# A change to a kernel

A Trainium2 kernel in raw Bass. Each change is traced through the code before it is run; then its result is given, and at the end why.

## The inputs

From the reference program:

~~~python
kernel_name = 'mk_gnn_resnorm_d4_gnn_r32_3bca52'
~~~

The reference program's inputs, by name, type and shape:

~~~text
x: float32 [3125, 128]
src: int32 [100000]
dst: int32 [100000]
edge_attr_16: float32 [100000, 16]
edge_attr_32: float32 [100000, 32]
edge_type_9: int32 [100000]
L0_gnn_Wl1: float32 [128, 128]
L0_gnn_bl1: float32 [128]
L0_gnn_Wr1: float32 [128, 128]
L0_gnn_Wl2: float32 [128, 128]
L0_gnn_bl2: float32 [128]
L0_gnn_Wr2: float32 [128, 128]
L1_gnn_W_msg: float32 [128, 128]
L1_gnn_b_msg: float32 [128]
L1_gnn_edge_embed: float32 [9, 128]
L1_gnn_W_ih: float32 [384, 128]
L1_gnn_W_hh: float32 [384, 128]
L1_gnn_b_ih: float32 [384]
L1_gnn_b_hh: float32 [384]
L2_gnn_vn_emb: float32 [1, 128]
L2_gnn_conv_edge_w: float32 [3, 16, 128]
L2_gnn_conv_edge_b: float32 [3, 128]
L2_gnn_conv_w1: float32 [3, 128, 256]
L2_gnn_conv_b1: float32 [3, 256]
L2_gnn_conv_w2: float32 [3, 256, 128]
L2_gnn_conv_b2: float32 [3, 128]
L2_gnn_bn_gamma: float32 [3, 128]
L2_gnn_bn_beta: float32 [3, 128]
L2_gnn_vn_w1: float32 [2, 128, 256]
L2_gnn_vn_b1: float32 [2, 256]
L2_gnn_vn_g1: float32 [2, 256]
L2_gnn_vn_be1: float32 [2, 256]
L2_gnn_vn_w2: float32 [2, 256, 128]
L2_gnn_vn_b2: float32 [2, 128]
L2_gnn_vn_g2: float32 [2, 128]
L2_gnn_vn_be2: float32 [2, 128]
L3_gnn_Wl0: float32 [128, 128]
L3_gnn_bl0: float32 [128]
L3_gnn_Wr0: float32 [128, 128]
L3_gnn_br0: float32 [128]
L3_gnn_We0: float32 [32, 128]
L3_gnn_att0: float32 [4, 32]
L3_gnn_b0: float32 [128]
L3_gnn_g0: float32 [128]
L3_gnn_be0: float32 [128]
L3_gnn_Wl1: float32 [128, 128]
L3_gnn_bl1: float32 [128]
L3_gnn_Wr1: float32 [128, 128]
L3_gnn_br1: float32 [128]
L3_gnn_We1: float32 [32, 128]
L3_gnn_att1: float32 [4, 32]
L3_gnn_b1: float32 [128]
L3_gnn_g1: float32 [128]
L3_gnn_be1: float32 [128]
L3_gnn_Wl2: float32 [128, 128]
L3_gnn_bl2: float32 [128]
L3_gnn_Wr2: float32 [128, 128]
L3_gnn_br2: float32 [128]
L3_gnn_We2: float32 [32, 128]
L3_gnn_att2: float32 [1, 128]
L3_gnn_b2: float32 [128]
L3_gnn_g2: float32 [128]
L3_gnn_be2: float32 [128]
~~~

## The kernel

This version passes the check below. Parts that the changes do not touch are left out, as marked.

~~~python
import concourse.bass as bass
from concourse import mybir
from contextlib import ExitStack
F32, I32 = mybir.dt.float32, mybir.dt.int32
ALU, ACT, AX = mybir.AluOpType, mybir.ActivationFunctionType, mybir.AxisListType
P = 128
D = 128
N, E = 3125, 100000
TILES = -(-N // P)
NP = TILES * P
CH = 4
GE = CH * P
GROUPS = -(-E // GE)
CHUNKS = GROUPS * CH
EP = GROUPS * GE
STEPS = GROUPS + TILES - 1
RING = 8
# ... lines 18 to 24 stand in the diff
EPS = 1e-5
INV = (1.0 + EPS) ** -0.5
# ... lines 27 to 32 stand in the diff
            "L3_gnn_g0", "L3_gnn_be0", "L3_gnn_g1", "L3_gnn_be1"]
VEC_ROWS = (["L0_gnn_bl1", "L0_gnn_bl2", "L3_gnn_g2", "L3_gnn_be2"]
            + [f"L3_gnn_{v}{l}" for l in range(3) for v in ("bl", "br", "att", "b")])
def stages():
    whole = lambda *names: [(*n, False) for n in names]
    pieces = lambda *names: [(*n, True) for n in names]
    def norm(name):
# ... lines 40 to 51 stand in the diff
            yield from norm("sage")
        yield from pieces(("pe", f"sage {l} transpose"), ("act", f"sage {l} transposed"))
# ... lines 54 to 82 left out
ORDER = list(stages())
ENGINE = {name: engine for engine, name, _ in ORDER}
TURNS = {name: sum(not s[2] for s in ORDER[:k]) for k, (_, name, _) in enumerate(ORDER)}
PIECES = {name: sum(s[2] for s in ORDER[:k]) for k, (_, name, _) in enumerate(ORDER)}
def build(nc, a, out):
    ctx = ExitStack()
    with ctx:
        def sb(name, shape, dt=F32):
            return ctx.enter_context(nc.sbuf_tensor(name, shape, dt))
        def sem(name):
            return ctx.enter_context(nc.semaphore(name))
        res = sb("res", [P, NP])
        ht = sb("ht", [P, NP])
        agg = sb("agg", [P, NSP * 16])
        hr = sb("hr", [P, NP])
        w1 = sb("w1", [P, NP])
        w2 = sb("w2", [P, NP])
        xrb = sb("xrb", [P, TILES * 3 * D], BF16)
        right_parts = xrb[:, :].rearrange("p (t k f) -> p k t f", k=3, f=D)
        xr = xrb[:, :].bitcast(F32)
        cnt = xr[0:TYPES + 1, :]
        rdeg = sb("rdeg", [P, TILES])
# ... lines 105 to 110 left out
        ident = sb("ident", [P, P])
        identb = sb("identb", [P, P], BF16)
        iota_d = sb("iota_d", [P, P])
        iota_t = sb("iota_t", [P, TYPES])
        iota_s = sb("iota_s", [P, NSP])
        pcol = sb("pcol", [P, 3])
        ones = sb("ones", [P, P])
        selcnt = sb("selcnt", [TYPES + 1, 1])
        ends, endi, past_g = hr[:, 2000:2000 + GROUPS], hr[0:TILES - 1, 2200:2200 + GROUPS].bitcast(I32), \
# ... lines 120 to 125 stand in the diff
        idx_in = xr[:, 0:3 * CHUNKS].bitcast(I32).rearrange("p (k c) -> p k c", k=3)
        packed = w1[:, 0:GROUPS * 16]
        fields = agg
        fview = fields[:, :].rearrange("p (s f c) -> p s f c", f=4, c=CH)
# ... lines 130 to 136 stand in the diff
        need_i = sb("need_i", [1, NSP], I32)
        slot_i = sb("slot_i", [1, NSP], I32)
        RW = CHUNKS // CROWS * P
# ... lines 140 to 150 stand in the diff
        WT = [hr[:, RING * P + i * CH * 132:RING * P + (i + 1) * CH * 132] for i in range(2)]
        spare = [w[:, k * 512:(k + 1) * 512] for w in (w1, w2) for k in range(6)]
        rows = spare[0:RING]
# ... lines 154 to 176 left out
        W = {}
# ... lines 178 to 187 left out
        ps = ctx.enter_context(nc.psum_tensor("ps", [P, 4096], F32))
        def bank(i, n=512, p=P):
# ... lines 190 to 195 stand in the diff
        loaded = sem("loaded")
        lists_in = sem("lists_in")
        stored = sem("stored")
        dlink = sem("dlink")
        alink = sem("alink")
        plink = sem("plink")
        fcopy = sem("fcopy")
        n_loads, n_lists = len(loads) + 1, 6
        gathered = [sem(f"gathered{q}") for q in range(RING)]
# ... lines 205 to 210 stand in the diff
            d["gathered"], d["gathered before"] = gathered, list(before["gathered"])
            if name[:3] == "gat":
                used = [NSG // RING] * RING
            else:
                used = [-(-(GROUPS - q) // RING) for q in range(RING)]
                d["landed"], d["passes before"] = groups_landed, len(EDGES)
            before["gathered"] = [b + 16 * CH * k for b, k in zip(before["gathered"], used)]
            d["listed"], d["listed before"] = lists_made, before["listed"]
            before["listed"] += (GROUPS if "landed" in d else NSG) // 2 + 1
            if rows:
                d["edge_data"], d["rows"], d["rows before"] = edge_rows_in, rows, before["rows"]
                before["rows"] += 16 * rows * NSG // RING
# ... lines 223 to 236 stand in the diff
                eng.wait_ge(turn, TURNS[name])
            if PIECES[name]:
                for p in range(len(COLS)):
                    eng.wait_ge(piece[p], PIECES[name])
        def by_piece(eng, name):
            assert (name, True) in [s[1:] for s in ORDER]
            eng.wait_ge(turn, TURNS[name])
            for p, (c, w) in enumerate(COLS):
                if PIECES[name]:
# ... lines 246 to 252 stand in the diff
        def held(eng, semaphore, value):
            if not (isinstance(value, int) and value < 1):
                eng.wait_ge(semaphore, value)
        def on(s):
            return not isinstance(s, int) or s >= 0
        def walk(eng, body, ahead=0, rounds=1, each_turn=None):
            for s in range(-ahead, PEEL):
                body(s, s % RING)
            span = rounds * RING
            with eng.Fori(0, (STEPS - PEEL) // span) as j:
                if each_turn:
                    each_turn()
                for k in range(PEEL, PEEL + span):
                    body(j * span + k, k % RING)
# ... lines 267 to 272 stand in the diff
            sp.dma_start(endi[:, :], a["dst_ends"].to_broadcast([TILES - 1, GROUPS])).then_inc(lists_in, 16)
            for k, name in enumerate(("dst_cols", "next_cols", "type_cols")):
                sp.dma_start(idx_in[:, k, :], a[name]).then_inc(lists_in, 16)
            sp.dma_start(rows_i[:, :], a["dst_rows"].rearrange("(p k) e -> p (k e)", p=CROWS)).then_inc(lists_in, 16)
# ... lines 277 to 280 left out
            def store(made, x, dst):
                for p, (c, w) in enumerate(COLS):
                    sp.wait_ge(piece[p], PIECES[made] + 1)
                    t = c // P
                    sp.dma_start(dst[t * P:t * P + w].rearrange("(t p) f -> p t f", p=P),
                                 x[:, c:c + w].rearrange("p (t f) -> p t f", f=D)).then_inc(stored, 16)
# ... lines 287 to 298 left out
                        load(j * RING + u, u)
            sp.wait_ge(turn, TURNS["step order"] + 1)
# ... lines 301 to 308 stand in the diff
                    sp.dma_start(ea1[u % 4][0:64, :], a["ea16"][bass.ds(g * 64, 64), :]).then_inc(GIN[l]["edge_data"][u], 16)
                edge_rows(GIN[l], f"gin {l} edges", 4, gin_parts)
            for l in range(3):
                store(f"gat {l} left out", hr, table)
                H = HEADS[l]
# ... lines 314 to 328 left out
        def _(pool):
            n = 0
            def link(ins):
                nonlocal n
                n += 1
                ins.then_inc(plink, 1)
                pool.wait_ge(plink, n)
            for m in (ident, ones, selcnt):
                pool.memset(m[:, :], 0.0 if m is not ones else 1.0).then_inc(plink, 1)
                n += 1
            pool.memset(eps[:, :], EPS)
# ... lines 340 to 346 stand in the diff
            link(pool.affine_select(out=ident[:, :], in_=ident[:, :], compare_op=ALU.not_equal, fill=1.0, base=0,
                                    pattern=[[-1, P]], channel_multiplier=1))
            link(pool.affine_select(out=selcnt[:, :], in_=selcnt[:, :], compare_op=ALU.not_equal, fill=1.0, base=-TYPES,
                                    pattern=[[0, 1]], channel_multiplier=1))
            exact = dict(allow_small_or_imprecise_dtypes=True)
# ... lines 352 to 377 stand in the diff
                    held(pool, S["weighted"], 2 * k + 2 - RING)
                    pool.wait_ge(S["listed"], k + (1 + S["listed before"]))
# ... lines 380 to 382 left out
                def announce(k, slot, S=S):
                    for part in range(2):
                        q = (2 * slot + part) % RING
                        pool.wait_ge(S["gathered"][q], (k * 2 + (part - q)) * (16 * CH // RING)
                                     + (16 * CH + S["gathered before"][q]))
                    pool.sem_inc(S["landed"], 2)
# ... lines 389 to 395 stand in the diff
                    fetch_rows(slot, 0)
                    if not (isinstance(k, int) and k < 1):
                        announce(k - 1, (slot - 1) % RING)
                    fetch_rows(slot, 1)
                pairs, fetch = (NSG // 2, fetch_steps) if attention else (GROUPS // 2, fetch_groups)
# ... lines 401 to 411 stand in the diff
                        fetch(j * RING + k, k % RING)
                pool.wait_ge(S["listed"], pairs + 1 + S["listed before"])
# ... lines 414 to 416 left out
        def _(act):
            n = 0
            def stage(name):
                assert ENGINE[name] == "act"
                begin(act, name)
# ... lines 422 to 424 left out
            def root_of(name):
                for p, _, ts in pieces(name):
                    act.activation(root[:, ts.start:ts.stop], st[:, ts.start:ts.stop, 1], ACT.Sqrt,
                                   bias=eps[:, 0:1]).then_inc(piece[p], 1)
            def out_of_psum(name, dst, func=ACT.Copy, **more):
                for p, cs, _ in pieces(name):
                    if func == ACT.Copy:
                        act.copy(dst[:, cs], ps[:, cs]).then_inc(piece[p], 1)
                    else:
                        act.activation(dst[:, cs], ps[:, cs], func, **more).then_inc(piece[p], 1)
            def order_fields(s):
                g = act.value_load(group_i[0:1, bass.ds(s, 1)], min_val=0, max_val=GROUPS - 1)
                act.copy(fields[:, bass.ds(s * 16, 16)], packed[:, bass.ds(g * 16, 16)]).then_inc(fcopy, 1)
            act.wait_ge(turn, TURNS["step order"])
# ... lines 439 to 464 stand in the diff
                act.activation(w1[:, cs], w1[:, cs], ACT.Tanh, bias=W["col_L1_gnn_b_ih"][:, 2:3]).then_inc(piece[p], 1)
            out_of_psum("gru z gate", w2, ACT.Sigmoid, bias=gbias[:, 1:2])
            root_of("gru norm root")
            out_of_psum("gru transposed", ht, ACT.Identity, bias=vn[:, 0:1])
            for l in range(3):
# ... lines 470 to 477 left out
                if l < 2:
                    stage(f"gin {l} virtual up out")
                    for k in range(2):
                        v = act.activation(vm[:, k:k + 1], ps[:, 512 * k:512 * k + 1], ACT.Relu,
                                           scale=vs1[:, 2 * l + k:2 * l + k + 1], bias=vb1[:, 2 * l + k:2 * l + k + 1])
                    v.then_inc(turn, 1)
                    stage(f"gin {l} virtual down out")
                    act.activation(vt[:, :], ps[:, 0:1], ACT.Relu, scale=vs2[:, l:l + 1],
                                   bias=vb2[:, l:l + 1]).then_inc(turn, 1)
                for k in range(2):
                    out_of_psum(f"gin {l} up {k} out", w2 if k == 0 else hr, ACT.Relu,
                                bias=W["col_L2_gnn_conv_b1"][:, 2 * l + k:2 * l + k + 1])
                out_of_psum(f"gin {l} down out", w1, ACT.Relu if l < 2 else ACT.Identity,
                            scale=bnv[:, 2 * l:2 * l + 1], bias=bnv[:, 2 * l + 1:2 * l + 2])
            root_of("gin norm root")
            for l in range(3):
                H = HEADS[l]
                C = D // H
# ... lines 496 to 539 left out
        def _(pe):
            def stage(name):
                assert ENGINE[name] == "pe"
                begin(pe, name)
# ... lines 544 to 561 left out
            def scatter(s, u, S):
                if not (isinstance(s, int) and s < 2):
                    pe.wait_ge(S["added"], s - 1)
                for c in range(CH):
                    m = pe.matmul(bank(u % 2, P), rows[u][:, c * D:(c + 1) * D], OH[u][:, c * P:(c + 1) * P],
                                  start=(c == 0), stop=(c == CH - 1))
# ... lines 568 to 604 stand in the diff
            features_of("gru hn", (Whh[2], ht))
# ... lines 606 to 609 left out
            for l in range(3):
# ... lines 611 to 620 left out
                def body(s, u, S=S, project=project):
                    project(s + 1, (u + 1) % RING)
                    pe.wait_ge(S["onehot"], s + 1)
                    pe.wait_ge(S["rectified"], s + 1)
                    scatter(s, u, S).then_inc(S["scattered"], 1)
# ... lines 626 to 643 left out
            for l in range(3):
                H = HEADS[l]
                C = D // H
                KH = CH * H
# ... lines 648 to 708 left out
        def _(dve):
            n = 0
            def link(ins):
                nonlocal n
                n += 1
                ins.then_inc(dlink, 1)
                dve.wait_ge(dlink, n)
            def stage(name):
                assert ENGINE[name] == "dve"
                begin(dve, name)
# ... lines 719 to 739 left out
            targets = bank(7, P)
            def one_hot(s, u, S):
                dve.tensor_tensor(OH[u][:, :].rearrange("p (c d) -> p c d", d=P),
                                  dloc[:, bass.ds(s * CH, CH)][:, :, None].to_broadcast([P, CH, P]),
                                  targets[:, None, :].to_broadcast([P, CH, P]), ALU.is_equal).then_inc(S["onehot"], 1)
            def finish(S):
                if "landed" in S:
                    dve.wait_ge(S["landed"], GROUPS * (1 + S["passes before"]))
                for q in range(RING):
                    if "landed" not in S:
                        dve.wait_ge(S["gathered"][q], landed(NSG - RING + q, q, S, "gathered"))
                    if "rows" in S:
                        dve.wait_ge(S["edge_data"][q], landed(NSG - RING + q, q, S, "rows"))
                dve.wait_ge(S["added"], STEPS)
                dve.sem_inc(turn, 1)
            stage("step tables 1")
            dve.wait_ge(lists_in, 16 * n_lists)
            link(dve.tensor_copy(ends[0:TILES - 1, :], endi[:, :]))
# ... lines 758 to 769 stand in the diff
            link(dve.tensor_copy(tile_i[0:1, :], tstep[0:1, :]))
# ... lines 771 to 776 left out
            link(dve.tensor_scalar(taken_i[:, :], taken_g[:, :], 1.0, None, ALU.add))
# ... lines 778 to 784 stand in the diff
            link(dve.tensor_tensor(pk[:, 2], pk[:, 2], pk[:, 1], ALU.not_equal))
            link(dve.tensor_scalar(pk[:, 2], pk[:, 2], pcol[:, 2:3], None, ALU.max))
            dve.tensor_scalar(pk[:, 3], pk[:, 3], 0.0, float(TYPES - 1), ALU.max, ALU.min).then_inc(turn, 1)
            dve.wait_ge(turn, TURNS["step order"])
            def order_fields(s):
                g = dve.value_load(group_i[0:1, bass.ds(s, 1)], min_val=0, max_val=GROUPS - 1)
                dve.tensor_copy(fields[:, bass.ds(s * 16, 16)], packed[:, bass.ds(g * 16, 16)]).then_inc(fcopy, 1)
# ... lines 792 to 804 stand in the diff
            rv, pv = rows_f.rearrange("p (k e) -> p k e", e=P), pen.rearrange("p (k e) -> p k e", e=P)
# ... lines 806 to 818 left out
            for scale, bias, g, b, be in ((vs1, vb1, "vn_g1", "vn_b1", "vn_be1"), (vs2, vb2, "vn_g2", "vn_b2", "vn_be2")):
                link(dve.tensor_scalar(scale[:, :], V[g][:, :], INV, None, ALU.mult))
                link(dve.tensor_tensor(bias[:, :], V[b][:, :], scale[:, :], ALU.mult))
                link(dve.tensor_tensor(bias[:, :], bias[:, :], V[be][:, :], ALU.add))
# ... lines 823 to 860 stand in the diff
                        ins = dve.scalar_tensor_tensor(out=w1[:, cs], in0=ps[:, cs], scalar=rdeg[:, t:t + 1],
                                                       in1=W[f"L0_gnn_bl{l}"][:, :], op0=ALU.mult, op1=ALU.add)
                    ins.then_inc(piece[p], 1)
                for p, cs, _ in pieces(f"sage {l} add"):
                    dve.tensor_tensor(w1[:, cs], w1[:, cs], ps[:, cs], ALU.add).then_inc(piece[p], 1)
            for p, cs, ts in pieces("sage norm stats"):
# ... lines 867 to 874 stand in the diff
            for p, cs, _ in pieces("gru in add"):
                dve.tensor_tensor(w1[:, cs], w1[:, cs], ps[:, cs], ALU.add).then_inc(piece[p], 1)
            for p, cs, _ in pieces("gru state"):
                link(dve.tensor_tensor(hr[:, cs], ht[:, cs], w1[:, cs], ALU.subtract))
                link(dve.tensor_tensor(hr[:, cs], hr[:, cs], w2[:, cs], ALU.mult))
                dve.tensor_tensor(hr[:, cs], hr[:, cs], w1[:, cs], ALU.add).then_inc(piece[p], 1)
# ... lines 881 to 884 left out
            for l in range(3):
# ... lines 886 to 892 left out
                def add_term(s, u, S=S):
                    need = dve.value_load(need_i[0:1, bass.ds(s, 1)], min_val=1, max_val=GROUPS)
                    at = dve.value_load(slot_i[0:1, bass.ds(s, 1)], min_val=0, max_val=(RING - 1) * CH * D)
# ... lines 896 to 901 left out
                def body(s, u, S=S, add_term=add_term):
                    one_hot(s + 1, (u + 1) % RING, S)
                    add_term(s + 1, (u + 1) % RING)
                    add_sums(s, u, S)
# ... lines 906 to 924 left out
            for l in range(3):
                H = HEADS[l]
                C = D // H
                KH = CH * H
# ... lines 929 to 979 left out
                    dve.tensor_tensor(msg[u % 2], G[u][:, :], term[u % 2], ALU.add).then_inc(S["summed"], 1)
# ... lines 981 to 1028 left out
                def body(s, u):
                    for work, k in plan:
                        if on(s + k):
                            work(s + k, (u + k) % RING)
# ... lines 1033 to 1115 left out
~~~

## The check

Each version is built for the chip and then run in the instruction-level simulator with its race detector on. The run must end, and the outputs must be finite and agree with the reference within bounds. A version can fail by a data race, a semaphore race, a deadlock, NaN or inf, wrong values, a read of memory that it has not written, or a refusal by the build. The simulator fills memory that was never written with NaN and refuses most reads of bytes that still belong to an earlier tile.

## Change 1, to the kernel above

~~~diff
--- before.py
+++ after.py
@@ -18,7 +18,7 @@
 PEEL = 12
 NSG = STEPS + 4
 NSP = STEPS + 12
-BF16 = mybir.dt.bfloat16
+BF16, F16 = mybir.dt.bfloat16, mybir.dt.float16
 TYPES = 9
 CROWS = GROUPS // 2
 BIG = 1e30
@@ -27,6 +27,13 @@
 COLS = [(a, min(512, NP - a)) for a in range(0, NP, 512)]
 DVE_SHARE, ACT_SHARE = 72, 96
 AHEAD = 7
+HALF = NP // 2
+CB = 8
+GROUPS_B = CHUNKS // CB
+STEPS_B = GROUPS_B + TILES - 1
+COUNTED = NP + TYPES + 1
+BLOCKS = [range(4 * b, min(4 * b + 4, TILES)) for b in range(-(-TILES // 4))]
+BANKS = len(BLOCKS)
 assert (STEPS - PEEL) % (2 * RING) == 0 and NSG % (2 * RING) == 0 and CHUNKS % CROWS == 0
 VEC_COLS = ["L2_gnn_vn_emb", "L2_gnn_conv_b1", "L2_gnn_conv_b2", "L2_gnn_bn_gamma", "L2_gnn_bn_beta", "L2_gnn_vn_b1",
             "L2_gnn_vn_g1", "L2_gnn_vn_be1", "L2_gnn_vn_b2", "L2_gnn_vn_g2", "L2_gnn_vn_be2", "L1_gnn_b_ih", "L1_gnn_b_hh",
@@ -40,12 +47,11 @@
         return pieces(("dve", f"{name} norm stats"), ("act", f"{name} norm root"), ("dve", f"{name} norm out"))
     yield from whole(("pool", "constants"), ("dve", "step tables 1"), ("pe", "sum of tile ends"),
                      ("dve", "step tables 2"))
+    yield from whole(("dve", "step order"), ("dve", "adjacency"))
     yield from pieces(("pe", "transpose x"), ("act", "x transposed"))
-    yield from whole(("dve", "step order"))
+    yield from whole(("pe", "type counts"), ("act", "type counts out"))
     for l in (1, 2):
         yield from whole(("dve", f"sage {l} edges"))
-        if l == 1:
-            yield from whole(("pe", "degrees"), ("dve", "one over degree"))
         yield from pieces(("pe", f"sage {l} neighbours"), ("dve", f"sage {l} mean"), ("pe", f"sage {l} self"),
                           ("dve", f"sage {l} add"), ("act", f"sage {l} relu"))
         if l == 2:
@@ -120,6 +126,16 @@
             hr[:, 2400:2400 + GROUPS]
         past, gstep = hr[:, 2600:2600 + NSP], hr[:, 2900:2900 + NSP]
         gl = sb("gl", [P, 1])
+        past_b, tstep_b = hr[:, 1100:1100 + STEPS_B], hr[:, 1300:1300 + STEPS_B]
+        gl_b = sb("gl_b", [P, 1])
+        keep = sb("keep", [P, STEPS_B])
+        first_node = sb("first_node", [P, STEPS_B])
+        tile_b = sb("tile_b", [1, STEPS_B], I32)
+        group_b = sb("group_b", [1, STEPS_B], I32)
+        ends_b = sb("ends_b", [TILES - 1, 1], I32)
+        half_b = sb("half_b", [TILES - 1, 1], I32)
+        type_counts = sb("type_counts", [P, TILES * (TYPES + 1)])
+        node_ids = xr[:, NP:NP + HALF].bitcast(F16)
         tstep = sb("tstep", [P, NSP])
         tile_i = sb("tile_i", [1, NSP], I32)
         group_i = sb("group_i", [1, NSP], I32)
@@ -130,7 +146,6 @@
         src_i = sb("src_i", [P, NSP * CH], I32)
         dloc = sb("dloc", [P, NSP * CH])
         last = sb("last", [P, NSP * CH])
-        etype = hr[:, 1024:1024 + NSP * CH]
         src_g = sb("src_g", [P, CHUNKS + 2 * CH], I32)
         taken_g = sb("taken_g", [1, GROUPS])
         taken_i = sb("taken_i", [1, GROUPS], I32)
@@ -140,11 +155,20 @@
         rows_i = hr[0:CROWS, 0:RW].bitcast(I32)
         rows_f = w2[0:CROWS, 0:RW]
         pen = w2[0:CROWS, RW:2 * RW]
-        Gall = sb("gathered_rows", [P, RING * CH * D])
+        arena = sb("rows_and_onehots", [P, 2 * RING * CH * D])
+        Gall = arena[:, 0:RING * CH * D]
         G = [Gall[:, i * CH * D:(i + 1) * CH * D] for i in range(RING)]
-        OH = [sb(f"OH{i}", [P, CH * P]) for i in range(RING)]
+        OH = [arena[:, (RING + i) * CH * P:(RING + i + 1) * CH * P] for i in range(RING)]
         OHB = [sb(f"OHB{i}", [P, CH * P], BF16) for i in range(2)]
-        TOH = [sb(f"TOH{i}", [P, CH, TYPES + 1]) for i in range(2)]
+        TOHB = [sb(f"TOHB{i}", [P, CB, TYPES + 1], BF16) for i in range(2)]
+        local_dst = [sb(f"local_dst{i}", [P, CB]) for i in range(2)]
+        SOH = [x[:, i * HALF:(i + 1) * HALF].bitcast(BF16) for x in (w2, hr, ht, agg) for i in range(2)]
+        OHB8 = [xr[:, i * CB * P // 2:(i + 1) * CB * P // 2].bitcast(BF16) for i in range(2)]
+        far8 = xr[:, CB * P:2 * CB * P]
+        counts = [arena[:, i * COUNTED:(i + 1) * COUNTED] for i in range(2)]
+        by_target = [w1[:, :], w2[:, :]]
+        by_source = [arena[:, 0:NP], arena[:, NP:2 * NP], hr[:, :]]
+        ADJ = [w1[:, :], w2[:, :], arena[:, 0:NP], arena[:, NP:2 * NP]]
         ea1 = [sb(f"ea1{i}", [65, P]) for i in range(4)]
         pn = [sb(f"pn{i}", [16, P]) for i in range(RING)]
         ea4 = [hr[:, i * P:(i + 1) * P] for i in range(RING)]
@@ -190,6 +214,8 @@
             return ps[0:p, 512 * i:512 * i + n]
         turned = bank(0, CH * P // 2).bitcast(BF16)
         table = nc.dram_tensor("node_table", (NP, D), F32, kind="Internal").ap()
+        adjacency = nc.dram_tensor("adjacency", (TILES * P, NP), F32, kind="Internal").ap()
+        adjacency_t = nc.dram_tensor("adjacency_turned", (TILES * P, NP), F32, kind="Internal").ap()
         pen_rows = nc.dram_tensor("penalty_rows", (GROUPS * 16, P), F32, kind="Internal").ap()
         turn = sem("turn")
         piece = [sem(f"piece{p}") for p in range(len(COLS))]
@@ -205,6 +231,15 @@
         edge_rows_in = [sem(f"edge_rows{q}") for q in range(RING)]
         pairs_begun = sem("pairs_begun")
         lists_made, groups_landed = sem("lists_made"), sem("groups_landed")
+        source_onehot, source_used = sem("source_onehot"), sem("source_used")
+        local_targets, far_targets, target_onehot = sem("local_targets"), sem("far_targets"), sem("target_onehot")
+        bank_counted, bank_added, counts_out = sem("bank_counted"), sem("bank_added"), sem("counts_out")
+        blocks_turned, blocks_copied, turned_stored = sem("blocks_turned"), sem("blocks_copied"), sem("turned_stored")
+        counts_in = [sem(f"counts_in{i}") for i in range(len(ADJ))]
+        summed_up, sums_out = sem("summed_up"), sem("sums_out")
+        PARTS = BANKS + 1
+        FLUSH = 32
+        FIRST_IN = [16 * len(range(i, TILES, 2)) if i < 2 else 0 for i in range(len(ADJ))]
         before = dict(rows=0, listed=0, gathered=[0] * RING)
         def sems(name, *kinds, rows=0):
             d = {k: sem(f"{name}_{k}") for k in ("onehot", "scattered", "added", *kinds)}
@@ -223,14 +258,14 @@
             EDGES.append(name)
             return d
         EDGES = []
-        SUM = {p: sems(p, "rows_out") for p in ("sage 1 edges", "sage 2 edges", "gru edges")}
+        SUMS = ("sage 2 edges", "gru edges")
         GIN = [sems(f"gin {l} edges", "projected", "summed", "rectified", rows=1) for l in range(3)]
         GAT = [sems(f"gat {l} edges", "turned", "onehot_t", "projected", "summed", "leaky", "attended", "score",
                     "score_t", "scanned", "scan_back", "seg_rhs", "seg_max", "seg_out", "chunk_max", "step_max",
                     "new_max", "max_drop", "kept",
                     "far", "scale", "max_of_edge", "delta", "fall", "weight", "weighted", "rescaled", rows=2)
                for l in range(3)]
-        ALL = [*SUM.values(), *GIN, *GAT]
+        ALL = [*GIN, *GAT]
         HEADS = [4, 4, 1]
         def begin(eng, name):
             if TURNS[name]:
@@ -246,7 +281,7 @@
                     eng.wait_ge(piece[p], PIECES[name])
                 yield p, slice(c, c + w), range(c // P, (c + w) // P)
         STORES = 16 * 4
-        PASS_TABLES = ("sage 2 edges", "gru edges", *[f"gin {l} edges" for l in range(3)],
+        PASS_TABLES = (*[f"gin {l} edges" for l in range(3)],
                        *[f"gat {l} edges" for l in range(3)])
         IN_TABLE = {name: STORES + 16 * len(COLS) * (k + 1) for k, name in enumerate(PASS_TABLES)}
         block = ctx.enter_context(nc.Block())
@@ -267,6 +302,14 @@
         def landed(s, u, S, what):
             n, before = (CH, S["gathered before"][u]) if what == "gathered" else (S["rows"], S["rows before"])
             return (s - u) * (16 * n // RING) + (16 * n + before)
+        def by_twos(eng, body):
+            for s in range(2):
+                body(s, s)
+            with eng.Fori(1, STEPS_B // 2) as j:
+                for u in range(2):
+                    body(j * 2 + u, u)
+        def columns_of(b):
+            return slice(BLOCKS[b][0] * P, (BLOCKS[b][-1] + 1) * P)
         @block.sync
         def _(sp):
             sp.dma_start(src_g[:, 0:CHUNKS], a["src_cols"]).then_inc(lists_in, 16)
@@ -301,8 +344,34 @@
             pen_dst = pen_rows.rearrange("(p k h c) e -> h p k (c e)", k=2, h=4, c=CH)
             for h in range(4):
                 sp.dma_start(pen_dst[h], pen.rearrange("p (k x) -> p k x", k=2)).then_inc(stored, 16)
-            store("sage 1 relu", hr, table)
-            store("sage norm out", res, table)
+            begin(sp, "adjacency")
+            sp.sem_inc(counts_out, 1)
+            for t in range(TILES):
+                steps, at = STEPS_B, (STEPS_B - 1) % 2 * COUNTED
+                if t < TILES - 1:
+                    steps = sp.value_load(ends_b[t:t + 1, 0:1], min_val=1, max_val=STEPS_B)
+                    at = sp.value_load(half_b[t:t + 1, 0:1], min_val=0, max_val=COUNTED)
+                sp.wait_ge(bank_added, steps * PARTS)
+                sp.wait_ge(counts_out, FLUSH * t + 1)
+                sp.dma_start(adjacency[t * P:(t + 1) * P, :], arena[:, bass.ds(at, NP)]).then_inc(counts_out, 16)
+                sp.dma_start(type_counts[:, t * (TYPES + 1):(t + 1) * (TYPES + 1)],
+                             arena[:, bass.ds(at + NP, TYPES + 1)]).then_inc(counts_out, 16)
+            begin(sp, "sage 1 edges")
+            sp.wait_ge(counts_out, FLUSH * TILES + 1)
+            for t in range(TILES + 1):
+                if t < TILES:
+                    held(sp, blocks_turned, BANKS * (t - 1))
+                    sp.dma_start(by_target[t % 2], adjacency[t * P:(t + 1) * P, :]).then_inc(counts_in[t % 2], 16)
+                if t > 0:
+                    sp.wait_ge(blocks_copied, BANKS * t)
+                    sp.dma_start(adjacency_t[(t - 1) * P:t * P, :], by_source[(t - 1) % 3]).then_inc(turned_stored, 16)
+            sp.wait_ge(turned_stored, 16 * TILES)
+            for k, name in enumerate(SUMS):
+                begin(sp, name)
+                for t in range(TILES):
+                    i = k * TILES + t
+                    held(sp, summed_up, TILES + i - len(ADJ) + 1 if i >= len(ADJ) else 0)
+                    sp.dma_start(ADJ[i % len(ADJ)], adjacency_t[t * P:(t + 1) * P, :]).then_inc(counts_in[i % len(ADJ)], 16)
             for l in range(3):
                 store(f"gin {l} rows out", hr, table)
                 def gin_parts(g, u, l=l):
@@ -340,7 +409,7 @@
             pool.memset(src_g[:, CHUNKS:CHUNKS + 2 * CH], 0).then_inc(plink, 1)
             n += 1
             for i in range(2):
-                pool.memset(TOH[i][:, :, :], 1.0)
+                pool.memset(TOHB[i][:, :, :], 1.0)
             for i in range(4):
                 pool.memset(ea1[i][:, :], 1.0)
             pool.wait_ge(plink, n)
@@ -352,26 +421,27 @@
             pool.iota(iota_d[:, :], [[1, P]], base=0, channel_multiplier=0, **exact)
             pool.iota(iota_t[:, :], [[1, TYPES]], base=0, channel_multiplier=0, **exact)
             pool.iota(iota_s[:, :], [[1, NSP]], base=0, channel_multiplier=0, **exact)
+            pool.iota(node_ids, [[1, NP]], base=-HALF, channel_multiplier=0, **exact)
             pool.iota(pcol[:, 0:1], [[0, 1]], base=0, channel_multiplier=1, **exact)
             pool.iota(pcol[:, 1:2], [[0, 1]], base=P, channel_multiplier=P, **exact).then_inc(turn, 1)
             def order_fields(s):
                 g = pool.value_load(group_i[0:1, bass.ds(s, 1)], min_val=0, max_val=GROUPS - 1)
                 pool.tensor_copy(fields[:, bass.ds(s * 16, 16)], packed[:, bass.ds(g * 16, 16)]).then_inc(fcopy, 1)
+            pool.wait_ge(turn, TURNS["step order"])
+            with pool.Fori(0, (NSP - DVE_SHARE - ACT_SHARE) // 8) as j:
+                for i in range(8):
+                    order_fields(j * 8 + (DVE_SHARE + ACT_SHARE + i))
             for S, name in zip(ALL, EDGES):
-                src = a["x"] if name == "sage 1 edges" else table
                 attention = "rows before" in S and "turned" in S
                 index = src_i if attention else src_g
-                if name == "sage 1 edges":
-                    pool.wait_ge(lists_in, 16 * n_lists)
-                else:
-                    pool.wait_ge(stored, IN_TABLE[name])
+                pool.wait_ge(stored, IN_TABLE[name])
                 def list_rows(k, slot, S=S, index=index):
                     pool.tensor_copy(idx8[slot][:, :], index[:, bass.ds(k * 2 * CH, 2 * CH)]).then_inc(S["listed"], 1)
-                def fetch_rows(slot, part, S=S, src=src):
+                def fetch_rows(slot, part, S=S):
                     for i in range(part * CH, (part + 1) * CH):
                         q = (2 * slot + part) % RING
                         pool.indirect_dma_start(
-                            out=G[q][:, (i % CH) * D:(i % CH + 1) * D], out_offset=None, in_=src[:, :],
+                            out=G[q][:, (i % CH) * D:(i % CH + 1) * D], out_offset=None, in_=table[:, :],
                             in_offset=bass.IndirectOffsetOnAxis(ap=idx8[slot][:, i:i + 1], axis=0),
                         ).then_inc(S["gathered"][q], 16)
                 def fetch_steps(k, slot, S=S, list_rows=list_rows, fetch_rows=fetch_rows):
@@ -389,7 +459,7 @@
                 def fetch_groups(k, slot, S=S, list_rows=list_rows, fetch_rows=fetch_rows, announce=announce):
                     if not (isinstance(k, int) and k < RING // 2):
                         done = pool.value_load(taken_i[0:1, bass.ds(k * 2 + (1 - RING), 1)], min_val=1, max_val=STEPS)
-                        pool.wait_ge(S["summed"] if "summed" in S else S["rows_out"], done)
+                        pool.wait_ge(S["summed"], done)
                         pool.sem_inc(pairs_begun, 1)
                     pool.wait_ge(S["listed"], k + (1 + S["listed before"]))
                     list_rows(k + 1, (slot + 1) % RING)
@@ -401,11 +471,6 @@
                 peeled = RING + pairs % RING
                 list_rows(0, 0)
                 for k in range(peeled):
-                    if name == "sage 1 edges" and k == RING // 2:
-                        pool.wait_ge(turn, TURNS["step order"])
-                        with pool.Fori(0, (NSP - DVE_SHARE - ACT_SHARE) // 8) as j:
-                            for i in range(8):
-                                order_fields(j * 8 + (DVE_SHARE + ACT_SHARE + i))
                     fetch(k, k % RING)
                 with pool.Fori(0, (pairs - peeled) // RING) as j:
                     for k in range(peeled, peeled + RING):
@@ -439,26 +504,36 @@
             with act.Fori(0, ACT_SHARE // 8) as j:
                 for k in range(8):
                     order_fields(j * 8 + (DVE_SHARE + k))
-            def copy_rows(name):
-                S = SUM[name]
-                begin(act, name)
-                def body(s, u):
-                    need = act.value_load(need_i[0:1, bass.ds(s, 1)], min_val=1, max_val=GROUPS)
-                    at = act.value_load(slot_i[0:1, bass.ds(s, 1)], min_val=0, max_val=(RING - 1) * CH * D)
-                    held(act, S["scattered"], s - RING + 1)
-                    act.wait_ge(S["landed"], need + S["passes before"] * GROUPS)
-                    act.copy(rows[u], Gall[:, bass.ds(at, CH * D)]).then_inc(S["rows_out"], 1)
-                walk(act, body)
+            begin(act, "adjacency")
+            def target_onehots(s, u):
+                act.wait_ge(local_targets, s + 1)
+                held(act, target_onehot, s)
+                for c in range(CB):
+                    act.activation(far8[:, c * P:(c + 1) * P], iota_d[:, :], ACT.Abs, scale=-1.0,
+                                   bias=local_dst[u][:, c:c + 1]).then_inc(far_targets, 1)
+                act.wait_ge(far_targets, s * CB + CB)
+                held(act, bank_counted, s * PARTS - PARTS)
+                act.activation(OHB8[u], far8, ACT.Relu, scale=-1.0, bias=1.0).then_inc(target_onehot, 1)
+            by_twos(act, target_onehots)
             out_of_psum("x transposed", ht)
-            act.wait_ge(stored, STORES)
+            begin(act, "type counts out")
+            for c, w in COLS:
+                m = act.copy(cnt[:, c:c + w], ps[0:TYPES + 1, c:c + w])
+            m.then_inc(turn, 1)
+            begin(act, "sage 1 edges")
+            for t in range(TILES):
+                if t >= 3:
+                    act.wait_ge(turned_stored, 16 * (t - 2))
+                    act.wait_ge(summed_up, t - 2)
+                for b in range(BANKS):
+                    act.wait_ge(blocks_turned, BANKS * t + b + 1)
+                    act.copy(by_source[t % 3][:, columns_of(b)], ps[:, columns_of(b)]).then_inc(blocks_copied, 1)
             for l in (1, 2):
-                copy_rows(f"sage {l} edges")
                 for p, cs, _ in pieces(f"sage {l} relu"):
                     act.activation(hr[:, cs], w1[:, cs], ACT.Relu).then_inc(piece[p], 1)
                 if l == 2:
                     root_of("sage norm root")
                 out_of_psum(f"sage {l} transposed", ht)
-            copy_rows("gru edges")
             out_of_psum("gru messages out", w2)
             out_of_psum("gru r gate", w1, ACT.Sigmoid, bias=gbias[:, 0:1])
             for p, cs, _ in pieces("gru n"):
@@ -568,37 +643,68 @@
                 return m
             stage("sum of tile ends")
             pe.matmul(bank(1, GROUPS, 1), ones[0:TILES - 1, 0:1], past_g[0:TILES - 1, :], start=True, stop=True)
+            pe.matmul(bank(2, STEPS_B), ones[0:TILES - 1, :], past_b[0:TILES - 1, :], start=True, stop=True)
             pe.matmul(bank(0, NSP), ones[0:TILES - 1, :], past[0:TILES - 1, :], start=True, stop=True).then_inc(turn, 1)
+            begin(pe, "adjacency")
+            def count_edges(s, u):
+                pe.wait_ge(target_onehot, s + 1)
+                for pair in range(0, CB, 2):
+                    pe.wait_ge(source_onehot, s * CB + (pair + 2))
+                    for b in range(PARTS):
+                        if pair == 0 and not (isinstance(s, int) and s < 1):
+                            pe.wait_ge(bank_added, s * PARTS + (b + 1 - PARTS))
+                        for c in (pair, pair + 1):
+                            to = ps[:, columns_of(b)] if b < BANKS else bank(BANKS, TYPES + 1)
+                            of = SOH[c][:, columns_of(b)] if b < BANKS else TOHB[u][:, c, :]
+                            m = pe.matmul(to, OHB8[u][:, c * P:(c + 1) * P], of, start=(c == 0), stop=(c == CB - 1))
+                        if pair == CB - 2:
+                            m.then_inc(bank_counted, 1)
+                    if pair < CB - 2:
+                        m.then_inc(source_used, 1)
+            by_twos(pe, count_edges)
             pe.wait_ge(loaded, 16 * n_loads)
             transpose_all("transpose x", res)
+            stage("type counts")
+            pe.wait_ge(counts_out, FLUSH * TILES + 1)
+            for t in range(TILES):
+                m = pe.transpose(ps[0:TYPES + 1, t * P:(t + 1) * P],
+                                 type_counts[:, t * (TYPES + 1):(t + 1) * (TYPES + 1)], ident[:, :])
+            m.then_inc(turn, 1)
+            begin(pe, "sage 1 edges")
+            def turn_tile(t):
+                pe.wait_ge(counts_in[t % 2], 16 * (t // 2 + 1))
+                for b in range(BANKS):
+                    if t:
+                        pe.wait_ge(blocks_copied, BANKS * (t - 1) + b + 1)
+                    for j in BLOCKS[b]:
+                        m = pe.transpose(ps[:, j * P:(j + 1) * P], by_target[t % 2][:, j * P:(j + 1) * P], ident[:, :])
+                    m.then_inc(blocks_turned, 1)
+            def sum_tile(to, x, adj):
+                for j in range(TILES):
+                    m = pe.matmul(to, x[:, j * P:(j + 1) * P], adj[:, j * P:(j + 1) * P],
+                                  start=(j == 0), stop=(j == TILES - 1))
+                m.then_inc(summed_up, 1)
+            turn_tile(0)
+            for t in range(TILES):
+                if t + 1 < TILES:
+                    turn_tile(t + 1)
+                pe.wait_ge(blocks_copied, BANKS * (t + 1))
+                held(pe, sums_out, t)
+                sum_tile(bank(BANKS, P), res, by_source[t % 3])
+            def sum_rows(name, x):
+                begin(pe, name)
+                for t in range(TILES):
+                    i = SUMS.index(name) * TILES + t
+                    pe.wait_ge(counts_in[i % len(ADJ)], 16 * (i // len(ADJ) + 1) + FIRST_IN[i % len(ADJ)])
+                    pe.wait_ge(sums_out, TILES + i - 3)
+                    sum_tile(bank(i % 4, P), x, ADJ[i % len(ADJ)])
             for l in (1, 2):
-                S = SUM[f"sage {l} edges"]
-                begin(pe, f"sage {l} edges")
-                def body(s, u, S=S, l=l):
-                    pe.wait_ge(S["rows_out"], s + 1)
-                    pe.wait_ge(S["onehot"], s + 1)
-                    m = scatter(s, u, S)
-                    if l == 1:
-                        for c in range(CH):
-                            m = pe.matmul(bank(2 + u % 2, P, TYPES + 1), TOH[u % 2][:, c, :],
-                                          OH[u][:, c * P:(c + 1) * P], start=(c == 0), stop=(c == CH - 1))
-                    m.then_inc(S["scattered"], 1)
-                walk(pe, body)
-                if l == 1:
-                    stage("degrees")
-                    for t in range(TILES):
-                        m = pe.matmul(ps[:, t:t + 1], cnt[:, t * P:(t + 1) * P], selcnt[:, :], start=True, stop=True)
-                    m.then_inc(turn, 1)
+                if l == 2:
+                    sum_rows("sage 2 edges", hr)
                 rows_of(f"sage {l} neighbours", agg, W[f"L0_gnn_Wl{l}"][:, :])
                 rows_of(f"sage {l} self", ht, W[f"L0_gnn_Wr{l}"][:, :])
                 transpose_all(f"sage {l} transpose", hr if l == 1 else res)
-            S = SUM["gru edges"]
-            begin(pe, "gru edges")
-            def body(s, u):
-                pe.wait_ge(S["rows_out"], s + 1)
-                pe.wait_ge(S["onehot"], s + 1)
-                scatter(s, u, S).then_inc(S["scattered"], 1)
-            walk(pe, body)
+            sum_rows("gru edges", res)
             Wih, Whh = ([W[f"L1_gnn_W_{v}h"][:, k * D:(k + 1) * D] for k in range(3)] for v in "ih")
             features_of("gru messages", (W["L1_gnn_W_msg"][:, :], agg), (W["L1_aug"][:, :], cnt))
             features_of("gru r", (Wih[0], w2), (Whh[0], ht))
@@ -758,12 +864,28 @@
             link(dve.tensor_scalar(pcol[:, 2:3], pcol[:, 0:1], float(P - 1), None, ALU.is_equal))
             link(dve.tensor_scalar(ends[0:TILES - 1, :], ends[0:TILES - 1, :], pcol[0:TILES - 1, 1:2], None, ALU.is_lt))
             link(dve.tensor_reduce(gl[0:TILES - 1, :], ends[0:TILES - 1, :], AX.X, ALU.add))
+            link(dve.tensor_reduce(gl_b[0:TILES - 1, :], ends[0:TILES - 1, :].rearrange("p (g h) -> p h g", h=2)[:, 1],
+                                   AX.X, ALU.add))
+            link(dve.tensor_tensor(gl_b[0:TILES - 1, :], gl_b[0:TILES - 1, :], pcol[0:TILES - 1, 0:1], ALU.add))
+            link(dve.tensor_scalar(past_b[0:TILES - 1, :], iota_s[0:TILES - 1, 0:STEPS_B], gl_b[0:TILES - 1, 0:1], None,
+                                   ALU.is_gt))
+            link(dve.tensor_copy(half_b[:, :], gl_b[0:TILES - 1, :]))
+            link(dve.tensor_scalar(half_b[:, :], half_b[:, :], 1, None, ALU.bitwise_and))
+            link(dve.tensor_scalar(half_b[:, :], half_b[:, :], float(COUNTED), None, ALU.mult))
+            link(dve.tensor_scalar(ends_b[:, :], gl_b[0:TILES - 1, :], 1.0, None, ALU.add))
             link(dve.tensor_scalar(past_g[0:TILES - 1, :], iota_s[0:TILES - 1, 0:GROUPS], gl[0:TILES - 1, 0:1], None,
                                    ALU.is_ge))
             link(dve.tensor_tensor(gl[0:TILES - 1, :], gl[0:TILES - 1, :], pcol[0:TILES - 1, 0:1], ALU.add))
             dve.tensor_scalar(past[0:TILES - 1, :], iota_s[0:TILES - 1, :], gl[0:TILES - 1, 0:1], None,
                               ALU.is_gt).then_inc(turn, 1)
             stage("step tables 2")
+            link(dve.tensor_copy(tstep_b, bank(2, STEPS_B)))
+            link(dve.memset(keep[:, 0:1], 0.0))
+            link(dve.tensor_tensor(keep[:, 1:STEPS_B], tstep_b[:, 1:STEPS_B], tstep_b[:, 0:STEPS_B - 1], ALU.is_equal))
+            link(dve.tensor_scalar(first_node[:, :], tstep_b, float(P), None, ALU.mult))
+            link(dve.tensor_copy(tile_b[0:1, :], tstep_b[0:1, :]))
+            link(dve.tensor_tensor(tstep_b[0:1, :], iota_s[0:1, 0:STEPS_B], tstep_b[0:1, :], ALU.subtract))
+            link(dve.tensor_copy(group_b[0:1, :], tstep_b[0:1, :]))
             link(dve.tensor_copy(tstep[:, :], bank(0, NSP)))
             link(dve.tensor_tensor(gstep[:, :], iota_s[:, :], tstep[:, :], ALU.subtract))
             link(dve.tensor_scalar(gstep[:, :], gstep[:, :], float(GROUPS - 1), None, ALU.min))
@@ -778,7 +900,7 @@
             pk = packed.rearrange("p (g f c) -> p f g c", f=4, c=CH)
             def chunks(x):
                 return x.rearrange("p (g c) -> p g c", c=CH)
-            dve.tensor_copy(pk[:, 0], chunks(src_g[:, 0:CHUNKS]))
+            dve.tensor_scalar(pk[:, 0], chunks(src_g[:, 0:CHUNKS]), float(HALF), None, ALU.subtract)
             dve.tensor_copy(pk[:, 1], chunks(idx_in[:, 0, :]))
             dve.tensor_copy(pk[:, 3], chunks(idx_in[:, 2, :]))
             link(dve.tensor_copy(pk[:, 2], chunks(idx_in[:, 1, :])))
@@ -792,13 +914,11 @@
             with dve.Fori(0, DVE_SHARE // 8) as j:
                 for k in range(8):
                     order_fields(j * 8 + k)
-            link(dve.memset(cnt[:, :], 0.0))
             dve.wait_ge(fcopy, NSP)
             def stepped(x):
                 return x[:, :].rearrange("p (s c) -> p s c", c=CH)
-            dve.tensor_copy(stepped(src_i), fview[:, :, 0])
+            dve.tensor_scalar(stepped(src_i), fview[:, :, 0], float(HALF), None, ALU.add)
             dve.tensor_copy(stepped(last), fview[:, :, 2])
-            dve.tensor_copy(stepped(etype), fview[:, :, 3])
             link(dve.tensor_scalar(tstep[:, :], tstep[:, :], float(P), None, ALU.mult))
             link(dve.tensor_tensor(stepped(dloc), fview[:, :, 1], tstep[:, :, None].to_broadcast([P, NSP, CH]),
                                    ALU.subtract))
@@ -823,38 +943,63 @@
             link(dve.tensor_tensor(gbias[:, :], V_gru[0][:, 0:2], V_gru[1][:, 0:2], ALU.add))
             dve.tensor_copy(identb[:, :], ident[:, :])
             dve.tensor_copy(vn[:, :], V["vn_emb"][:, :]).then_inc(turn, 1)
-            def sum_pass(S, first=False):
-                link(dve.memset(agg[:, 0:NP], 0.0))
-                link(dve.tensor_copy(targets, iota_d[:, :]))
-                def one_hot_all(s, u):
-                    if first:
-                        dve.tensor_tensor(TOH[u % 2][:, :, 0:TYPES],
-                                          etype[:, bass.ds(s * CH, CH)][:, :, None].to_broadcast([P, CH, TYPES]),
-                                          iota_t[:, None, :].to_broadcast([P, CH, TYPES]), ALU.is_equal)
-                    one_hot(s, u, S)
-                one_hot_all(0, 0)
-                def body(s, u):
-                    one_hot_all(s + 1, (u + 1) % RING)
-                    add_sums(s, u, S, first)
-                walk(dve, body)
-                finish(S)
-            def add_sums(s, u, S, first=False):
+            stage("adjacency")
+            dve.wait_ge(stored, STORES)
+            link(dve.memset(counts[1], 0.0))
+            def add_counts(s, u):
+                if not (isinstance(s, int) and s < 1):
+                    done = dve.value_load(tile_b[0:1, bass.ds(s - 1, 1)], min_val=0, max_val=TILES - 1)
+                    dve.wait_ge(counts_out, done * FLUSH + 1)
+                for b in range(PARTS):
+                    cs = columns_of(b) if b < BANKS else slice(NP, COUNTED)
+                    counted = ps[:, cs] if b < BANKS else bank(BANKS, TYPES + 1)
+                    dve.wait_ge(bank_counted, s * PARTS + (b + 1))
+                    dve.scalar_tensor_tensor(out=counts[u][:, cs], in0=counts[1 - u][:, cs], scalar=keep[:, bass.ds(s, 1)],
+                                             in1=counted, op0=ALU.mult, op1=ALU.add).then_inc(bank_added, 1)
+            def source_onehots(s, u):
+                g = dve.value_load(group_b[0:1, bass.ds(s, 1)], min_val=0, max_val=GROUPS_B - 1)
+                lists = packed[:, bass.ds(g * (4 * CB), 4 * CB)].rearrange("p (h f c) -> p h f c", h=2, f=4)
+                held(dve, target_onehot, s - 1)
+                dve.tensor_scalar(local_dst[u][:, :].rearrange("p (h c) -> p h c", h=2), lists[:, :, 1],
+                                  first_node[:, bass.ds(s, 1)], None, ALU.subtract).then_inc(local_targets, 1)
+                held(dve, bank_counted, s * PARTS - PARTS)
+                for h in range(2):
+                    dve.tensor_tensor(TOHB[u][:, h * CH:(h + 1) * CH, 0:TYPES],
+                                      lists[:, h, 3][:, :, None].to_broadcast([P, CH, TYPES]),
+                                      iota_t[:, None, :].to_broadcast([P, CH, TYPES]), ALU.is_equal)
+                for c in range(CB):
+                    if c == CB - 2 and not (isinstance(s, int) and s < 1):
+                        add_counts(s - 1, 1 - u)
+                    if c % 2 == 0 and c < CB - 2:
+                        held(dve, source_used, s * 3 + (c // 2 - 2))
+                    dve.tensor_scalar(SOH[c], node_ids, packed[:, bass.ds(g * (4 * CB) + (c // CH * 16 + c % CH), 1)], None,
+                                      ALU.is_equal).then_inc(source_onehot, 1)
+            by_twos(dve, source_onehots)
+            add_counts(STEPS_B - 1, (STEPS_B - 1) % 2)
+            dve.wait_ge(bank_added, STEPS_B * PARTS)
+            dve.sem_inc(turn, 1)
+            def sums_of(name):
+                stage(name)
+                first = 0 if name not in SUMS else TILES * (1 + SUMS.index(name))
+                for t in range(TILES):
+                    dve.wait_ge(summed_up, first + t + 1)
+                    summed = bank((first + t - TILES) % 4, P) if first else bank(BANKS, P)
+                    dve.tensor_copy(agg[:, t * P:(t + 1) * P], summed).then_inc(sums_out, 1)
+                dve.wait_ge(sums_out, first + TILES)
+                dve.sem_inc(turn, 1)
+            def add_sums(s, u, S):
                 t = dve.value_load(tile_i[0:1, bass.ds(s, 1)], min_val=0, max_val=TILES - 1)
                 if not (isinstance(s, int) and s < 1):
                     dve.wait_ge(S["added"], s)
                 dve.wait_ge(S["scattered"], s + 1)
                 w = agg[:, bass.ds(t * P, P)]
-                if first:
-                    cw = cnt[:, bass.ds(t * P, P)]
-                    dve.tensor_tensor(cw, cw, bank(2 + u % 2, P, TYPES + 1), ALU.add)
                 dve.tensor_tensor(w, w, bank(u % 2, P), ALU.add).then_inc(S["added"], 1)
+            dve.wait_ge(counts_out, FLUSH * TILES + 1)
+            link(dve.tensor_scalar(rdeg[:, :], type_counts[:, :].rearrange("p (t k) -> p t k", k=TYPES + 1)[:, :, TYPES], 1.0,
+                                   None, ALU.max))
+            link(dve.reciprocal(rdeg[:, :], rdeg[:, :]))
             for l in (1, 2):
-                stage(f"sage {l} edges")
-                sum_pass(SUM[f"sage {l} edges"], first=(l == 1))
-                if l == 1:
-                    stage("one over degree")
-                    link(dve.tensor_scalar(rdeg[:, :], ps[:, 0:TILES], 1.0, None, ALU.max))
-                    dve.reciprocal(rdeg[:, :], rdeg[:, :]).then_inc(turn, 1)
+                sums_of(f"sage {l} edges")
                 for p, _, ts in pieces(f"sage {l} mean"):
                     for t in ts:
                         cs = slice(t * D, (t + 1) * D)
@@ -867,8 +1012,7 @@
                 link(dve.tensor_tensor(w1[:, cs], hr[:, cs], res[:, cs], ALU.add))
                 row_stats(p, ts, w1)
             norm_out("sage norm out", res, w1)
-            stage("gru edges")
-            sum_pass(SUM["gru edges"])
+            sums_of("gru edges")
             for p, cs, _ in pieces("gru hn gated"):
                 dve.scalar_tensor_tensor(out=w1[:, cs], in0=ps[:, cs], scalar=V_gru[1][:, 2:3], in1=w1[:, cs],
                                          op0=ALU.add, op1=ALU.mult).then_inc(piece[p], 1)
~~~

### Trace

1. The diff in order.
 - Constants: F16, HALF=NP/2, CB=8, GROUPS_B, STEPS_B, COUNTED=NP+10, BLOCKS, BANKS.
 - Stage order: "adjacency" (dve), "type counts" (pe, act); "degrees" dropped.
 - Buffers: past_b/tstep_b in `hr`; small tables; `node_ids` in `xr`; `arena` replaces Gall and OH; SOH in w2, hr, ht, agg; OHB8 and far8 in `xr`; ADJ, by_target, by_source.
 - DRAM: adjacency, adjacency_t. New semaphores; SUM passes removed.
 - sync: adjacency stores, turn loads and stores, ADJ loads.
 - pool: TOHB memset, iota node_ids, order_fields moved.
 - act: target one-hots, type counts out, by_source copies.
 - pe: count_edges, type counts, turn_tile, sum_tile, sum_rows.
 - dve: step tables, add_counts, source_onehots, sums_of, rdeg.

2. Sizes. TILES=25, NP=3200, HALF=1600. GROUPS=ceil(100000/512)=196, CHUNKS=784, GROUPS_B=98, STEPS_B=122, STEPS=220, NSG=224, NSP=232. BLOCKS: six of 4 tiles and one of 1, so BANKS=7, PARTS=8. Block 6 is columns 3072:3200, bank 6; `bank(BANKS, TYPES+1)` is bank 7. All eight banks are used, each product within one bank. by_twos covers 2+60*2=122: `Fori(1, 61)` gives j=1..60, s=2..121. Correct.

3. Space in `xr`. xrb is 25*3*128=9600 bf16, so xr is 4800 fp32. cnt uses columns 0:3200 of partitions 0..9. node_ids takes 3200:4800 as 3200 fp16. OHB8[0] is 0:512, OHB8[1] 512:1024, far8 1024:2048. idx_in takes 0:2352. These do not meet node_ids. Act starts target one-hots after `begin(act, "adjacency")`, by which idx_in has been read. fp16 holds integers exactly to 2048; ids minus 1600 run -1600..1599. Exact. Sources are shifted likewise and restored by adding HALF for src_i.

4. Does src_i still agree? `pk[:,0]` is src-1600 and `stepped(src_i)` adds 1600; fp32 to I32. Padding sources lie in src_g as values; a padded destination decides whether they count. The padded edges' dst is not shown but old one-hot passes had the same rule (dst outside the tile gives zero). far8 with |dst-local| ≥1 gives relu(1-...)≤0. Correct, provided no fraction.

5. Space growth. arena 8192 fp32 equals Gall+OH: 32 KiB each before and after. Removed TOH 2*4*10*4=320 B; added TOHB 2*160 B, local_dst 64 B, keep and first_node 976 B, tile_b/group_b 976 B, type_counts 1000 B, and small ones padded. Growth is near 3 KiB. The total cannot be formed from printed lines.

6. Arena halves: counts[0] 0:3210, counts[1] 3210:6420; fits 8192. by_source 0:3200, 3200:6400, and hr. ADJ w1, w2, the two arena parts. pen, in w2[0:98, ...], is stored to pen_rows by `stored`; DVE waits `stored >= STORES`=64 before writing SOH in w2. Four transfers of 16: all. Good.

7. The step table. past_b uses `is_gt` of gl_b, gl_b = count of odd groups' ends below the tile's bound plus the tile index. The group end of a pair is ends[odd]. "p (g h) -> p h g" then `[:,1]` gives the odd groups. Number of steps up to tile t's last = gl_b+1, hence last step index gl_b. For old form: past = iota > gl+t. Same shape. ends_b=gl_b+1 and half = (gl_b&1)*3210 matches counts[u] with u = s%2. bitwise_and runs on int32 half_b. The immediate is 1; int in and out. After it, a multiply by 3210.0 on int32 gives 0 or 3210. `ends` is not overwritten between gl and gl_b. For TILES-1=24 the last step 121 gives at=1*3210. GROUPS_B-1=97 + 24=121 bounds.

8. Aliases in `hr`: past_b 1100:1222, tstep_b 1300:1422; ends 2000:2196; endi 2200:2396; past_g 2400:2596; past 2600:2832; gstep 2900:3132. rows_i is hr[0:98, 0:RW], RW=784/98*128=1024. No overlap. tstep_b's row 0 is rewritten after keep and first_node are done. SOH overlaying hr comes after "step order", where rows_i was converted.

9. SOH[6], SOH[7] sit in agg = fields. Fields are read by stepped(...) before the turn for "step order". NP ≤ 3712 columns. `last` use elsewhere is separate. SOH[4..5] in ht: "x transposed" writes ht afterwards. `packed` is w1[:, 0:3136]; SOH avoids w1. Good. res holds x loads, untouched.

10. The stage "adjacency" on DVE: turn is incremented once at the end; TURNS of others begin at the same value. The DVE one-hot loop: at s, c=0,2,4 wait source_used >= 3s+(c/2-2) for c<6. source_used increments per step for pairs 0,2,4 : 3 per step. For c=0 at s the prior use is step s-1 pair 0, which is number 3(s-1)+1=3s-2. c/2-2=-2: matches. c=2: 3s-1, c=4: 3s. c=6: prior use is covered by bank_counted inside add_counts(s-1), which waits for all 8 of step s-1. Also `held(dve, bank_counted, 8s-8)` covers TOHB[u] of s-2, all counted.

11. Can this deadlock? PE at step s, pair 0, part b waits bank_added ≥ 8(s-1)+b+1, i.e. add_counts(s-1), which DVE performs at c==6 of step s. PE at s pair 0 needs source_onehot 8s+2, issued before. At c=0 DVE waits source_used 3s-2, PE step s-1 pair 0: that needed add_counts(s-2), done at step s-1 c=6. Fine. c=4 wait 3s is pair 4 of step s-1, available without c=6 of step s. bank_counted of s-1 needs source_onehot of s-1 all. Runs. target_onehot for s: act waits local_targets s+1, target_onehot ≥ s, bank_counted 8s-8 (step s-2 done). DVE waits target_onehot s-1 for local_dst reuse. No circle.

12. add_counts(s) waits for the store of the half. Step s writes counts[s%2], waiting counts_out ≥ 32*tile(s-1)+1, reading counts[1-u]. Tile t's last step L is stored from half L%2; next write there is L+2, whose tile(L+1) ≥ t+1 → waits 32(t+1)+1, so tile t's stores complete. Step L+1 has tile(L)=t and needs tiles below t stored, fine. Sync's ticks: `sem_inc 1`, then per t waits 32t+1 exactly. Both DMAs of one tile share the semaphore, but 32 more is the full sum. Adequate. Yet every step reads counts[1-u] written by step s-1: is there a DVE wait on bank_added between? In add_counts(s), part b reads counts[1-u][cs] from add_counts(s-1) part b. The wait on bank_counted 8s+b+1 follows PE's wait on bank_added 8(s-1)+b+1 at the same part; the PE increments after it. So ordered through PE.

13. Is keep=0 times counts[1-u] safe? counts[1] is zeroed for s=0. Arena's first read is written. counts[0] written at s=0. Good. The memset is on counts[1] only, linked.

14. bank_added, one wait per tile by sync for `steps * PARTS`: monotone single incrementer. Sync's `at`, AP `arena[:, bass.ds(at, NP)]`: max 3210+3200=6410; at+NP+10=6420. In bounds.

15. One-hot ordering on DVE: TOHB write precedes source_onehot increments, without its own increment. PE waits source_onehot ≥ 8s+2, whose increments are of later DVE instructions. The PSUM page of the Trainium skill says ScalarE and VectorE queues are strict FIFO; a later DVE op's completion then follows earlier ones. Passing one_hot_all did likewise with TOH before one_hot's increment.

16. local_dst → act: local_targets waited. far8 reuse: act writes far8 for s after `held(act, target_onehot, s)`; relu of s-1 done. OHB8 PE reads wait target_onehot. Act reading far8 waits far_targets. bias=1.0 as a float immediate in act.activation Relu: eps was passed as a tile (`bias=eps[:, 0:1]`), gbias too. Whether a float bias is taken is a builder matter; the Trainium skill on ScalarE gives immediates for scale and bias. The same page says that abs appears in every set.

17. Type counts: stages are "transpose x" pieces, "x transposed" pieces, then "type counts". PE begins transpose x after turn from adjacency: PSUM is free as bank_added is complete. ht written by act: SOH in ht finished with PE, via bank_counted. cnt over OHB8: also done. type_counts transposes [128,10] to 10 by 128 in ps 0:3200. Act copies by 512: matches. PE waits counts_out 801; sync reaches 1+800. type counts stage waits pieces all: x transposed out.

18. Turn tiles. DVE stage "sage 1 edges", turn. sync's begin waits turn of "type counts out". by_target[0]=w1 was packed: finished. PE turn_tile(t) waits blocks_copied 7(t-1)+b+1. PE order: turn 0, turn 1, sum 0. Turn 1 waits on act copies of tile 0. Act for t≥3 waits turned_stored 16(t-2) and summed_up t-2. For t=3: stored tile 0, and sum 0 done. turned_stored is one semaphore for several stores: is more than one in flight? sync issues store(t-1) after blocks_copied 7t, with no wait for the previous. Act copying tile 3 waits 16 while stores 1 and 2 may be in flight. The DMA page of the Trainium skill warns that partial increments of a later DMA fill the count, so 16 alone does not mean store 0 landed. Store 2 needs blocks_copied 21, which is before act's tile 3. So if nothing else orders store 0 first, act may overwrite arena[:, 0:3200] while store 0 is still reading it.

19. Does another chain order store 0 before tile 3's copy? sync's loop does not wait turned_stored until 16*25. The loads at t use held(blocks_turned), not stores. summed_up t-2 orders PE only. None of these waits closes it by itself.

20. The same question for others. counts_in[t%2] : load t waits blocks_turned 7(t-1), so load t-2's data was consumed; PE turn t-1 waited load t-1. One in flight per semaphore. Sound. In ADJ loads, each index reloaded after summed_up. i=0: FIRST_IN = 208 for 13 even tiles, 192 for 12 odd. summed_up held: i=4 needs 25+1=26, sum 0 of sage 2. Sound. The initial ADJ load over arena follows turned_stored 400. w1 is then free after begin.

21. sage 1 use of hr: by_source[2]=hr, later relu writes hr after turn; sync's stores of hr could still be in flight, as relu does not wait turned_stored. Sage 1's relu pieces follow mean, which needs sums_of complete, not the last stores. Store 23 (23%3=2) from hr may be unfinished when `act.activation(hr...)` runs. Act's last wait, at t=24, is turned_stored 352. This is an unordered pair, w1 aside.

22. Forecast. The count chain closes. The turned_stored wait may admit several increments: perhaps a semaphore count that different stores can meet, at t=3 on; and hr overwritten by sage 1 relu. Act's `wait_ge(turned_stored, 16 * (t - 2))` with stores on one queue is the earliest met. Passing code also uses `stored` with multiple stores, but only at totals covering everything. A detector would name either the wait that different increments can satisfy or the overlap; the partial-total wait comes first in program order.

Verdict before the run: it fails with a semaphore race (chance of passing: 22 in 100).

### Result

The version failed with a data race.

~~~text
RaceCondition: Single-core race (core 0)
WRITE(hr) without proper synchronization with prior op READ(hr) that updates turned_stored to 384, but this WRITE only waited on turned_stored >= 368. The prior op is SDMA packets on HWDGE queue of SP (qSPDynamicHW) engines 0,1,2,3,4,5,6,7,8,9,10,11,12,13,14,15 (#164 on engine 0).
Prior Instruction I-1045 :  SP DMACopy wait:S[blocks_copied]>=168 out=[dt.float32@adjacency_turned_set+9420800:[[3200, 128], [1, 3200]]] in=[dt.float32@hr_set:[[3200, 128], [1, 3200]]] queue=qSPDynamicHW mode=Copy oob_is_err=True cce_op=AluOpType.bypass single_packet=False ant_dge_precooked=True  update:S[turned_stored]+=16
Current Instruction I-8923 : ACT Activation wait:S[piece0]>=6 out=[dt.float32@hr_set:[[3200, 128], [1, 512]]] in=[dt.float32@w1_set:[[3200, 128], [1, 512]], 0, 1, 0] func=ActivationFunctionType.Relu  update:S[piece0]++1
~~~

## Trying a fix

Step 21 found this pair. In the message, SP's I-1045, released by `blocks_copied` 168 = 7 * 24, stores tile 23 from `hr` and takes `turned_stored` to 384; ACT's I-8923 is the first sage 1 Relu into `hr`, credited with only 368. Step 18's worry about partial counts is met too, by issuing the stores one at a time.

~~~diff
--- before.py
+++ after.py
@@ -365,4 +365,5 @@
                 if t > 0:
                     sp.wait_ge(blocks_copied, BANKS * t)
+                    held(sp, turned_stored, 16 * (t - 1))
                     sp.dma_start(adjacency_t[(t - 1) * P:t * P, :], by_source[(t - 1) % 3]).then_inc(turned_stored, 16)
             sp.wait_ge(turned_stored, 16 * TILES)
@@ -529,4 +530,5 @@
                     act.wait_ge(blocks_turned, BANKS * t + b + 1)
                     act.copy(by_source[t % 3][:, columns_of(b)], ps[:, columns_of(b)]).then_inc(blocks_copied, 1)
+            act.wait_ge(turned_stored, 16 * TILES)
             for l in (1, 2):
                 for p, cs, _ in pieces(f"sage {l} relu"):
~~~

ACT now waits for 400, the total of all 25 stores, so the read of `hr` that ends at 384 precedes the Relu. The wait before each store keeps only one store counting on `turned_stored`, so every `16 * (t - 2)` in ACT's loop means whole stores. Each store waits only for earlier ones, which adds no circle, and no semaphore is added. The remaining risk is a later fault in reused buffers or left-out gin lines. Chance of passing: 79 in 100.

The patched version passed the check.

The run confirms that the two waits together remove the `hr` race and build without a circle; it was not run on a chip. The patch cures the fault. The wait before each store was never tested alone, so its need is not proven by a run. It gives up the overlap of successive `adjacency_t` stores, and ACT now waits for store 24 as well, where 384 would have covered `hr`.

## Why change 1 failed

The rule is that a DMA may still be reading its source until its semaphore has the full increment. The DMA page of the Trainium skill says that only the full 16 means that all data has landed. A compute engine that writes the buffer next must be ordered after that read, for example by its own wait or through another engine's. The `piece` chain orders PE's reads of `hr`, not the DMA's, and sync's wait for `16 * TILES` guards the later ADJ loads without holding ACT.

Before the change, no printed DMA read `hr` ahead of the sage 1 Relu; the store of `hr` followed it.

On a chip, relu values could enter `adjacency_t` and spoil the later sums. The work in between may hide it in time (not run).

The trace in hindsight. Step 22 went wrong. Step 21 had the exact pair, "Store 23 (23%3=2) from hr may be unfinished when `act.activation(hr...)` runs", yet step 22 ranked it below step 18's partial totals because that wait "comes first in program order". It was assumed, unchecked, that the checker would stop at a wait on a partial total of several stores. The failing run named the later Relu instead. The code showed this case plainly: ACT's last own wait, at t=24, is 352, and no ACT wait before the Relu reaches 384, the count that store 23 completes. The 368 that the message credits is short of 384 too.

Step 18's worry is a separate matter. The DMA page of the Trainium skill says that engine completions of a later DMA can fill the count when DMAs in flight share a semaphore. In the failing version only stores 1 and 2 can be in flight at t=3. The patched version issues each store only after the earlier ones have landed, so the partial totals there mean whole stores. By the code, ACT's wait for 400 alone removes the reported pair, since 400 is the total of all stores.

To carry over. When a buffer lent to a ring of DMA stores gets its next owner, compare the highest store count that the owner is ordered after, by its own waits or through another engine's, with the count of the last store from that buffer. A shortfall there, where nothing else shows that store complete, is a fault of its own.
